# A change to a kernel

A Trainium2 kernel in raw Bass. Each change is traced through the code before it is run; then its result is given, and at the end why.

## The inputs

The reference program's inputs, by name, type and shape:

~~~text
x: float32 [4, 384, 64, 64]
L0_conv_ln_w: float32 [384]
L0_conv_ln_b: float32 [384]
L0_conv_in_proj_w: float32 [1536, 384]
L0_conv_conv_w: float32 [768, 1, 4]
L0_conv_conv_b: float32 [768]
L0_conv_x_proj_w: float32 [56, 768]
L0_conv_dt_w: float32 [768, 24]
L0_conv_dt_b: float32 [768]
L0_conv_A_log: float32 [768, 16]
L0_conv_D: float32 [768]
L0_conv_out_proj_w: float32 [384, 768]
L1_conv_qkv_w: float32 [1152, 384]
L1_conv_proj_w: float32 [384, 384]
L1_conv_proj_b: float32 [384]
~~~

## The kernel

This version passes the check below. Parts that the changes do not touch are left out, as marked.

~~~python
from contextlib import ExitStack
import numpy as np
import concourse.bass as bass
from concourse import mybir
F32 = mybir.dt.float32
F32R = mybir.dt.float32r
U32 = mybir.dt.uint32
HIGH_BITS = 0xFFFFF000
ALU = mybir.AluOpType
ACT = mybir.ActivationFunctionType
AX = mybir.AxisListType
P = 128
NBATCH, DIM, L = 4, 384, 4096
NJ = DIM // P
CH = 512
CPB = L // CH
NCH = NBATCH * CPB
DIN = 2 * DIM
ND = DIN // P
NS = 16
RANK = DIM // 16
NT = CH // P
HALO = 3
GROUP_PARTS = 4
# ... lines 25 to 57 stand in the diff
def build(nc, x, ln_w, ln_b, w_in, conv_w, conv_b, w_x, w_dt, dt_b, a_log, d_skip, w_out,
          w_q, w_k, w_v, w_p, proj_b, out):
    xc_d = nc.dram_tensor("xc_spill", (NCH + 1, P, ND, CH), F32).ap()
    z_d = nc.dram_tensor("z_spill", (NCH + 1, P, ND, CH), F32).ap()
    bc_d = nc.dram_tensor("bc_spill", (NCH + 1, 2 * NS, CH), F32).ap()
    x1_d = nc.dram_tensor("x1", (NCH + 1, P, NJ, CH), F32).ap()
    with ExitStack() as ctx:
        ident = ctx.enter_context(nc.sbuf_tensor("ident", [P, P], F32))
        quarter = ctx.enter_context(nc.sbuf_tensor("quarter", [P, P], F32))
        mean_w = ctx.enter_context(nc.sbuf_tensor("mean_w", [P, P], F32))
        eps_col = ctx.enter_context(nc.sbuf_tensor("eps_col", [P, 1], F32))
        stats = ctx.enter_context(nc.sbuf_tensor("stats", [P, (NCH + 1) * NJ * 6], F32))
        gsc = ctx.enter_context(nc.sbuf_tensor("gsc", [P, NCH], F32))
        gbi = ctx.enter_context(nc.sbuf_tensor("gbi", [P, NCH], F32))
        input_statistics(nc, x, ident, quarter, mean_w, eps_col, stats)
        group_affine(nc, "in", stats, quarter, eps_col, gsc, gbi)
        scan_layer(nc, x, ln_w, ln_b, w_in, conv_w, conv_b, w_x, w_dt, dt_b, a_log, d_skip, w_out,
                   xc_d, z_d, bc_d, x1_d, ident, mean_w, eps_col, stats, gsc, gbi)
        group_affine(nc, "mid", stats, quarter, eps_col, gsc, gbi)
        attention_layer(nc, x1_d, w_q, w_k, w_v, w_p, proj_b, out, ident, gsc, gbi)
def input_statistics(nc, x, ident, quarter, mean_w, eps_col, stats):
    RX = 4
    with ExitStack() as ctx:
# ... lines 81 to 92 left out
        def _(dve):
# ... lines 94 to 97 left out
            for g in range(NCH // RX):
                for r in range(RX):
                    dve.wait_ge(loaded[r], g * 16 + 16)
                    for j in range(NJ):
                        at = (g * RX + (r + 1)) * (NJ * 6) + j * 6
                        nc.vector.bn_stats(stats[:, at:at + 6], xt[:, r, j, :]).then_inc(done, 1)
# ... lines 104 to 119 left out
def group_affine(nc, tag, stats, quarter, eps_col, gsc, gbi):
    with ExitStack() as ctx:
# ... lines 122 to 134 left out
        def _(dve):
# ... lines 136 to 142 left out
            nc.vector.tensor_tensor(dev[:], mv[:, :, 0], pm[:, 0:NBATCH], ALU.subtract).then_inc(dv, 1)
            dve.wait_ge(dv, 6)
            nc.vector.tensor_tensor(sq[:], dev[:], dev[:], ALU.mult).then_inc(dv, 1)
            dve.wait_ge(dv, 7)
            nc.vector.tensor_tensor(sq[:], sq[:], mv[:, :, 1], ALU.add).then_inc(dv, 1)
            dve.wait_ge(ac, 2)
            nc.vector.scalar_tensor_tensor(out=bi[:], in0=pm[:, 0:NBATCH], scalar=-1.0, in1=rs[:],
                                           op0=ALU.mult, op1=ALU.mult).then_inc(dv, 1)
            dve.wait_ge(dv, 9)
            for dst, src in ((gsc, rs), (gbi, bi)):
                wide = src[:].rearrange("p (b o) -> p b o", o=1).to_broadcast([P, NBATCH, CPB])
                nc.vector.tensor_copy(dst[:].rearrange("p (b c) -> p b c", c=CPB), wide).then_inc(dv, 1)
# ... lines 155 to 162 left out
        def _(act):
            act.preload_act_table_set(EXP_LN)
            act.wait_ge(mm, 2)
            nc.scalar.activation(rs[:], pv[:, 0:NBATCH], ACT.Ln, bias=eps_col[:, 0:1]).then_inc(ac, 1)
            act.wait_ge(ac, 1)
            nc.scalar.activation(rs[:], rs[:], ACT.Exp, scale=-0.5).then_inc(ac, 1)
            act.wait_ge(ac, 2)
def scan_layer(nc, x, ln_w, ln_b, w_in, conv_w, conv_b, w_x, w_dt, dt_b, a_log, d_skip, w_out,
               xc_d, z_d, bc_d, x1_d, ident, mean_w, eps_col, stats, gsc, gbi):
    with ExitStack() as ctx:
        def sb(name, shape):
            return ctx.enter_context(nc.sbuf_tensor(name, shape, F32))
        def sem(name):
            return ctx.enter_context(nc.semaphore(name))
        win = sb("win", [P, NJ, 2 * DIN])
        wx = sb("wx", [P, ND, 64])
        wdt = sb("wdt", [RANK, DIN])
        wout = sb("wout", [P, ND, NJ, P])
        cw = sb("cw", [P, ND, TAPS])
        cdiag = sb("cdiag", [P, ND, TAPS, P])
        cb = sb("cb", [P, ND])
        dtb = sb("dtb", [P, ND])
        dsk = sb("dsk", [P, ND])
        neg_a = sb("neg_a", [P, ND, NS])
        lnw = sb("lnw", [P, NJ])
# ... lines 188 to 194 stand in the diff
        xc = sb("xc", [P, ND, CH])
        back = xc[:, 0:NJ, :]
        zt = sb("zt", [P, 2, CH])
        squares = [zt[:, 0, :], zt[:, 1, :], xb[:, 0, 0:CH]]
        xd = sb("xd", [64, CH])
# ... lines 200 to 204 left out
        bb = sb("bb", [P, NS, CH])
        cc = sb("cc", [P, NS, CH])
        dbx = sb("dbx", [P, RB, CH])
        h = sb("h", [P, RH, CH])
        hc_v = sb("hc_v", [P, RV, CH])
        hc_g = sb("hc_g", [P, RG, CH])
        state_v = sb("state_v", [P, ND, NDV])
        state_g = sb("state_g", [P, ND, NPL])
        yt_s = sb("yt_s", [P, CH])
        yg = sb("yg", [P, ND, CH])
        def bank(name):
            return ctx.enter_context(nc.psum_tensor(name, [P, 512], F32))
        p_da = [bank(f"p_da{r}") for r in range(RD)]
        p_yt = [bank("p_yt0"), bank("p_yt1")]
        p_g = [bank("p_g0"), bank("p_g1")]
        rstd = p_g[0][:]
# ... lines 221 to 226 left out
        s_hcv = sem("hc_dve")
        s_hcg = sem("hc_pool")
        s_hvf = sem("hc_dve_used")
        s_hgf = sem("hc_pool_used")
# ... lines 231 to 235 left out
        s_dt = sem("dt_done")
# ... lines 237 to 240 left out
        s_gate = sem("gated")
        s_om = sem("out_mm")
        s_res = sem("residual_done")
# ... lines 244 to 246 left out
        s_lnd = sem("ln_dve")
        s_im = sem("in_mm")
        s_iev = sem("in_copied")
# ... lines 250 to 252 left out
        s_xd = sem("xd_done")
# ... lines 254 to 263 left out
        block = ctx.enter_context(nc.Block())
        N_LOADS = 11
        N_PREP = 5 + 1 + NJ + ND * TAPS
        def chunks(eng, body):
            for b in range(NBATCH):
# ... lines 269 to 276 stand in the diff
            for dst, src in ((win, w_in), (wx, w_x), (wdt, w_dt), (wout, w_out), (cw, conv_w), (cb, conv_b),
                             (dtb, dt_b), (dsk, d_skip), (neg_a, a_log), (lnw, ln_w), (lnb, ln_b)):
# ... lines 279 to 285 stand in the diff
                for k in range(2):
                    sp.wait_ge(s_xcs[k], i * 16 + 16)
                sp.dma_start(back, x[(i + (NCH - 1)) % NCH]).then_inc(s_rl, 16)
            def store_x1(i):
                sp.wait_ge(s_stat, i * NJ + NJ)
                sp.dma_start(x1_d[i], back).then_inc(s_os, 16)
# ... lines 292 to 295 left out
            def store_bc(q):
                sp.wait_ge(s_xd, q + 1)
                sp.dma_start(bc_d[q], xd[32:64, :]).then_inc(s_bcs, 16)
            def load_b(q, k):
                src = bc_d[q, 4 * k:4 * k + 4, :].rearrange("(o n) t -> o n t", o=1).to_broadcast([P, 4, CH])
                sp.dma_start(bb[:, 4 * k:4 * k + 4, :], src).then_inc(s_bl[k], 16)
            def load_c(q, k):
                src = bc_d[q, NS + 4 * k:NS + 4 * k + 4, :].rearrange("(o n) t -> o n t", o=1).to_broadcast([P, 4, CH])
                sp.dma_start(cc[:, 4 * k:4 * k + 4, :], src).then_inc(s_cl[k], 16)
            def load_xj(i, d):
                m = i * ND + d
                sp.wait_ge(s_dx, m + C_ONE)
                sp.wait_ge(s_u, m + C_ONE)
                if d % 2 == 0:
                    sp.wait_ge(s_xcs[d // 2], i * 16 + 16)
                sp.dma_start(xj[:], xc_d[i, :, d, :]).then_inc(s_xjl, 16)
            def load_zj(i, d):
                m = i * ND + d
                sp.wait_ge(s_gate, m + 1 + C_ONE)
# ... lines 315 to 323 stand in the diff
            sp.wait_ge(s_bcs, 16)
            for k in range(4):
                load_b(0, k)
                load_c(0, k)
            def body(i, kind, b):
                if kind == "image":
                    return
                q = i + 1
# ... lines 332 to 352 stand in the diff
                            load_b(q, k)
                            v = i * (ND * NDV) + 5 * NDV + sum(n < 4 * k + 4 for n in BY_DVE) + C_HCV
                            g = i * (ND * NPL) + 5 * NPL + sum(n < 4 * k + 4 for n in BY_POOL) + RH
                            sp.wait_ge(s_hcv, v)
                            sp.wait_ge(s_hcg, g)
# ... lines 358 to 361 left out
            load_residual(NCH)
            store_x1(NCH)
            sp.wait_ge(s_xl, (NCH + 2) * 16)
            sp.wait_ge(s_os, (NCH + 1) * 16)
            for s in s_xcs + s_zs + s_bl + s_cl:
                sp.wait_ge(s, (NCH + 1) * 16)
            sp.wait_ge(s_xjl, (NCH * ND + 1) * 16)
            sp.wait_ge(s_zjl, NCH * ND * 16 + C_ONE)
        @block.scalar
        def _(act):
            act.sem_inc(s_exp, NS)
            act.sem_inc(s_dx, C_ONE)
            act.sem_inc(s_yts, C_ONE)
            act.sem_inc(s_stv, C_STV)
            act.preload_act_table_set(EXP_LN)
            def scale(q, j):
                if j == 0:
                    act.wait_ge(s_xl, q * 16 + 16)
                at = slice(q % NCH, q % NCH + 1)
                nc.scalar.activation(xs[:, j, :], xs[:, j, :], ACT.Identity, scale=gsc[:, at],
                                     bias=gbi[:, at]).then_inc(s_lna, 1)
            def square(q, j):
                act.wait_ge(s_lnd, q * 6 + j + 1)
                if j == 0:
                    act.wait_ge(s_zs[2], q * 16)
                    act.wait_ge(s_im, q * 18)
                nc.scalar.activation(squares[j], xs[:, j, :], ACT.Square).then_inc(s_lna, 1)
            def ln_rstd(q):
                act.wait_ge(s_lnm, q * 2 + 2)
                nc.scalar.activation(rstd, rstd, ACT.Ln, bias=eps_col[:, 0:1]).then_inc(s_lna, 1)
            def exp_rstd(q):
                act.wait_ge(s_lna, q * 8 + 7)
                nc.scalar.activation(rstd, rstd, ACT.Exp, scale=-0.5).then_inc(s_lna, 1)
# ... lines 395 to 401 stand in the diff
                    nc.scalar.activation(xb[:, t % 2, 0:HALO], before, ACT.Copy).then_inc(s_head, 1)
                    nc.scalar.activation(xb[:, t % 2, HALO:], src[:], ACT.Identity, bias=in_b[:, t:t + 1])
                    act.wait_ge(s_head, q * ND + t + 1)
                    nc.scalar.activation(halo[:, t, :], src[:, CH - HALO:], ACT.Identity,
                                         bias=in_b[:, t:t + 1]).then_inc(s_iev, 1)
                elif part < 4:
# ... lines 408 to 412 left out
                    nc.scalar.activation(xc[:, t, :], src[:], ACT.Identity, bias=cb[:, t:t + 1]).then_inc(s_iev, 1)
                else:
                    if t > 0 and t % 2 == 0:
                        act.wait_ge(s_zs[t // 2 - 1], q * 16 + 16)
                    nc.scalar.activation(zt[:, t % 2, :], src[:], ACT.Identity,
                                         bias=in_b[:, ND + t:ND + t + 1]).then_inc(s_iev, 1)
            def silu(q, k):
                act.wait_ge(s_iev, q * 18 + 6 * k + 4)
                nc.scalar.activation(xc[:, 2 * k:2 * k + 2, :], xc[:, 2 * k:2 * k + 2, :], ACT.Silu).then_inc(s_si, 1)
                act.wait_ge(s_iev, q * 18 + 6 * k + 6)
                nc.scalar.activation(zt[:], zt[:], ACT.Silu).then_inc(s_si, 1)
                act.preload_act_table_set(EXP_LN)
            def copy_xd(q):
                act.wait_ge(s_xm, q + 1)
                act.wait_ge(s_bcs, q * 16)
                act.wait_ge(s_dtm, q * ND)
                nc.scalar.activation(xd[:], p_g[1][0:64, :], ACT.Copy).then_inc(s_xd, 1)
            def softplus(i, d):
                m = i * ND + d
# ... lines 432 to 438 stand in the diff
                act.wait_ge(s_xjl, m * 16 + 16)
                act.wait_ge(s_dxu, m)
                nc.scalar.activation(dx[:], xj[:], ACT.Copy, scale=dsk[:, d:d + 1]).then_inc(s_dx, 1)
            def copy_y(i, d):
                m = i * ND + d
                act.wait_ge(s_hvf, m * NDV + RV)
                act.wait_ge(s_hgf, m * NPL + RG)
                act.wait_ge(s_yb, m + C_ONE)
                nc.scalar.activation(yt_s[:], p_yt[(d + 1) % 2][:], ACT.Copy).then_inc(s_yts, 1)
            def decay(i, d, n):
                m, before = i * ND + d, (n - RD) % NS
                if n == 0:
                    act.wait_ge(s_dt, m + 1)
                if before in BY_DVE:
                    act.wait_ge(s_stv, m * NDV + BY_DVE.index(before) + 1 - (NDV if n < RD else 0) + C_STV)
                else:
                    act.wait_ge(s_scan, m * NS + n - RD + 1 + C_SCAN)
                nc.scalar.activation(p_da[n % RD][:], dt[:, d % 2, :], ACT.Exp, scale=neg_a[:, d, n:n + 1])\
                    .then_inc(s_exp, 1)
            def keep_state(i, d, n):
                m, k = i * ND + d, BY_DVE.index(n)
                act.wait_ge(s_hcv, m * NDV + k + 1 + C_HCV)
                nc.scalar.activation(state_v[:, d, k:k + 1], p_da[n % RD][:, CH - 1:CH], ACT.Copy).then_inc(s_stv, 1)
            for j in range(NJ):
                scale(0, j)
            act.wait_ge(s_w, 16 * N_LOADS)
            nc.scalar.activation(neg_a[:], neg_a[:], ACT.Exp).then_inc(s_prepa, 1)
            for j in range(NJ):
                square(0, j)
            act.wait_ge(s_prepm, 1)
            nc.scalar.activation(in_b[:], p_yt[0][:, 0:2 * ND], ACT.Copy).then_inc(s_prepa, 1)
            ln_rstd(0)
            exp_rstd(0)
            act.wait_ge(s_prepa, 2)
            act.wait_ge(s_prep, N_PREP)
            for k in range(18):
                copy_in(0, k, True)
# ... lines 476 to 481 stand in the diff
                decay(0, 0, n)
            def body(i, kind, b):
                if kind == "image":
                    return
                q = i + 1
                for d in range(ND):
                    after = (i, d + 1) if d < ND - 1 else (q, 0)
                    for n in range(NS):
                        if n in BY_DVE:
                            keep_state(i, d, n)
                        if n < NS - RD:
                            decay(i, d, n + RD)
                        else:
                            decay(*after, n + RD - NS)
                        if n == COPY_Y_AT:
                            copy_y(i, d)
                        if n == SOFTPLUS_AT:
                            softplus(*after)
# ... lines 500 to 509 stand in the diff
                            exp_rstd(q)
# ... lines 511 to 517 stand in the diff
            chunks(act, body)
            copy_y(NCH, 0)
        @block.vector
        def _(dve):
            dve.sem_inc(s_scan, C_SCAN)
            dve.sem_inc(s_hcv, C_HCV)
            dve.sem_inc(s_res, C_RES)
            dve.sem_inc(s_gate, C_ONE)
            dve.sem_inc(s_stg, C_ONE)
            nc.vector.memset(p_yt[1][:], 0.0).then_inc(s_prep, 1)
            nc.vector.memset(zj[:], 0.0).then_inc(s_prep, 1)
            nc.vector.memset(yg[:], 0.0).then_inc(s_prep, 1)
            nc.vector.memset(halo[:], 0.0).then_inc(s_prep, 1)
            nc.vector.memset(none[:], 0.0).then_inc(s_prep, 1)
# ... lines 532 to 543 stand in the diff
                dve.wait_ge(s_zjl, m * 16 + C_ONE)
                if d == 1:
                    dve.wait_ge(s_om, i * NJ + NJ)
                nc.vector.tensor_tensor(yg[:, e, :], zj[:], p_yt[(d + 1) % 2][:], ALU.mult).then_inc(s_gate, 1)
            def residual(i, j):
# ... lines 549 to 555 stand in the diff
            def scan(i, d, n):
                m, e = i * ND + d, (i * ND + d) * NS + n
                psum = p_da[n % RD][:]
                dve.wait_ge(s_exp, e + 1 + NS)
                dve.wait_ge(s_dbx, e + 1 + C_DBX)
                if n in BY_DVE:
                    k = BY_DVE.index(n)
                    dve.wait_ge(s_stv, m * NDV - ND * NDV + k + 1 + C_STV)
                    nc.vector.tensor_tensor_scan(psum, psum, dbx[:, n % RB, :], state_v[:, d, k:k + 1],
                                                 ALU.mult, ALU.add).then_inc(s_scan, 1)
                else:
                    k = BY_POOL.index(n)
                    dve.wait_ge(s_hcg, m * NPL + k + 1)
                    dve.wait_ge(s_stg, m * (NPL // RH) + k // RH + C_ONE)
                    nc.vector.tensor_tensor_scan(h[:, k % RH, :], psum, dbx[:, n % RB, :], state_g[:, d, k:k + 1],
                                                 ALU.mult, ALU.add).then_inc(s_scan, 1)
            def times_c(i, d, n):
                m, k = i * ND + d, BY_DVE.index(n)
                dve.wait_ge(s_scan, m * NS + n + 1 + C_SCAN)
                dve.wait_ge(s_hvf, m * NDV + k + 1)
                if d == 0 and n == min(k for k in BY_DVE if k // 4 == n // 4):
                    dve.wait_ge(s_cl[n // 4], i * 16 + 16)
                nc.vector.tensor_tensor(hc_v[:, (d * NDV + k) % RV, :], cc[:, n, :], p_da[n % RD][:], ALU.mult)\
                    .then_inc(s_hcv, 1)
            def keep_state(i, d, k):
                n = BY_POOL[k * RH + RH - 1]
                dve.wait_ge(s_scan, (i * ND + d) * NS + n + 1 + C_SCAN)
                nc.vector.tensor_reduce(state_g[:, d, k * RH:(k + 1) * RH], h[:, :, CH - 1:CH], AX.X, ALU.max)\
                    .then_inc(s_stg, 1)
            for j in range(NJ):
                centre(0, j)
            dve.wait_ge(s_w, 16 * N_LOADS)
            dve.wait_ge(s_prepa, 1)
            nc.vector.tensor_scalar(neg_a[:], neg_a[:], -1.0, None, ALU.mult).then_inc(s_prep, 1)
            for t in range(ND):
                for k in range(TAPS):
                    nc.vector.tensor_scalar(cdiag[:, t, k, :], ident[:], cw[:, t, k:k + 1], None, ALU.mult)\
                        .then_inc(s_prep, 1)
            dve.wait_ge(s_prepm, 1)
            for j in range(NJ):
                nc.vector.tensor_scalar(win[:, j, :], win[:, j, :], lnw[:, j:j + 1], None, ALU.mult)\
# ... lines 597 to 600 left out
            def body(i, kind, b):
                if kind == "image":
                    dve.wait_ge(s_stg, i * (ND * NPL // RH) + C_ONE)
                    dve.wait_ge(s_stv, i * (ND * NDV) + C_STV)
                    dve.wait_ge(s_scan, i * (ND * NS) + C_SCAN)
# ... lines 606 to 610 left out
                for d in range(ND):
                    for n in range(NS):
# ... lines 613 to 615 left out
                        if n == NS - 1 and n in BY_DVE:
                            times_c(i, d, n)
                        if n in BY_POOL and BY_POOL.index(n) % RH == RH - 1:
                            keep_state(i, d, BY_POOL.index(n) // RH)
# ... lines 620 to 629 stand in the diff
                            statistics(i, RESIDUAL_AT.index(g - 1))
            chunks(dve, body)
            gate(NCH, 0)
            for j in range(NJ):
                residual(NCH, j)
                statistics(NCH, j)
        @block.gpsimd
        def _(pool):
            pool.sem_inc(s_dbx, C_DBX)
            pool.sem_inc(s_u, C_ONE)
            pool.sem_inc(s_hcg, RH)
            def dt_x(i, d):
                m, r = i * ND + d, d % 2
                pool.wait_ge(s_dt, m + 1)
                pool.wait_ge(s_xjl, m * 16 + 16)
                pool.wait_ge(s_dbx, m * NS)
                nc.gpsimd.tensor_tensor(u[:, r, :], dt[:, r, :], xj[:], ALU.mult).then_inc(s_u, 1)
            def times_b(i, d, n):
                m = i * ND + d
                if n == 0:
                    pool.wait_ge(s_u, m + 1 + C_ONE)
                if d == 0 and n % 4 == 0:
                    pool.wait_ge(s_bl[n // 4], i * 16 + 16)
                pool.wait_ge(s_scan, m * NS + n - RB + 1 + C_SCAN)
                nc.gpsimd.tensor_tensor(dbx[:, n % RB, :], u[:, d % 2, :], bb[:, n, :], ALU.mult)\
                    .then_inc(s_dbx, 1)
            def times_c(i, d, n):
                m, k = i * ND + d, BY_POOL.index(n)
                pool.wait_ge(s_scan, m * NS + n + 1 + C_SCAN)
                pool.wait_ge(s_hgf, m * NPL + k + 1)
                if d == 0 and n == min(k for k in BY_POOL if k // 4 == n // 4):
                    pool.wait_ge(s_cl[n // 4], i * 16 + 16)
                nc.gpsimd.tensor_tensor(hc_g[:, (d * NPL + k) % RG, :], h[:, k % RH, :], cc[:, n, :], ALU.mult)\
                    .then_inc(s_hcg, 1)
            pool.wait_ge(s_w, 16 * N_LOADS)
            dt_x(0, 0)
            def body(i, kind, b):
                if kind == "image":
                    return
                for d in range(ND):
                    for n in range(NS):
                        times_b(i, d, n)
                        if n >= LAG and n - LAG in BY_POOL:
                            times_c(i, d, n - LAG)
                        if n == DT_X_AT:
                            dt_x(*((i, d + 1) if d < ND - 1 else (i + 1, 0)))
            chunks(pool, body)
        @block.tensor
        def _(pe):
            pe.sem_inc(s_hvf, RV)
            pe.sem_inc(s_hgf, RG)
# ... lines 681 to 765 stand in the diff
                last.then_inc(s_dxu, 1)
            def add_state(i, d, n):
                m = i * ND + d
                if n in BY_DVE:
                    k = BY_DVE.index(n)
                    pe.wait_ge(s_hcv, m * NDV + k + 1 + C_HCV)
                    product, used = hc_v[:, (d * NDV + k) % RV, :], s_hvf
                else:
                    k = BY_POOL.index(n)
                    pe.wait_ge(s_hcg, m * NPL + k + 1 + RH)
                    product, used = hc_g[:, (d * NPL + k) % RG, :], s_hgf
                for b in range(NT):
                    last = nc.tensor.matmul(p_yt[d % 2][:, b * P:(b + 1) * P], product[:, b * P:(b + 1) * P],
                                            ident[:], start=False, stop=n == NS - 1,
                                            is_transpose=True, skip_group_check=True)
                last.then_inc(used, 1)
            def turn_back(i, d):
                m = i * ND + d
                pe.wait_ge(s_yts, m + 1 + C_ONE)
                for b in range(NT):
                    last = nc.tensor.matmul(p_yt[(d + 1) % 2][:, b * P:(b + 1) * P], yt_s[:, b * P:(b + 1) * P],
                                            ident[:], start=True, stop=True, is_transpose=True)
                last.then_inc(s_yb, 1)
            mean(0)
            pe.wait_ge(s_w, 16 * N_LOADS)
            for t in range(2 * ND):
                for j in range(NJ):
# ... lines 793 to 807 stand in the diff
                q = i + 1
                for d in range(ND):
                    add_skip(i, d)
                    for n in range(NS):
# ... lines 812 to 819 stand in the diff
                                    out_step(i, j, t)
# ... lines 821 to 835 stand in the diff
                            add_state(i, d - 1, n - LAG_V + NS)
                        if n >= LAG_G and n - LAG_G in BY_POOL:
                            add_state(i, d, n - LAG_G)
                        if n < LAG_G and d > 0 and n - LAG_G + NS in BY_POOL:
                            add_state(i, d - 1, n - LAG_G + NS)
                for n in range(NS):
                    if n in BY_POOL and n >= NS - LAG_G:
                        add_state(i, ND - 1, n)
                    if n in BY_DVE and n >= NS - LAG_V:
                        add_state(i, ND - 1, n)
            chunks(pe, body)
            turn_back(NCH, 0)
            for j in range(NJ):
                for t in range(ND):
                    out_step(NCH, j, t, prepares=False)
def attention_layer(nc, x1, w_q, w_k, w_v, w_p, proj_b, out, ident, gsc, gbi):
    with ExitStack() as ctx:
        def sb(name, shape):
            return ctx.enter_context(nc.sbuf_tensor(name, shape, F32))
        def sem(name):
            return ctx.enter_context(nc.semaphore(name))
        def bank(name, shape=(P, 512)):
            return ctx.enter_context(nc.psum_tensor(name, list(shape), F32))
# ... lines 859 to 871 left out
        xn = sb("axn", [P, 2, NJ, CH])
# ... lines 873 to 919 left out
        def _(sp):
            for dst, src in ((wq, w_q), (wk, w_k), (wv, w_v), (wp, w_p), (pb, proj_b)):
                sp.dma_start(dst[:], src).then_inc(s_w, 16)
            for s in s_os:
                sp.sem_inc(s, C_ATT)
            for r in range(2):
                sp.dma_start(xn[:, r], x1[r + 1]).then_inc(s_xl[r], 16)
            sp.dma_start(x1s[:, 0], x1[1]).then_inc(s_rl[0], 16)
            def body(g, half, r):
# ... lines 929 to 932 left out
                sp.dma_start(x1s[:, 1 - r], x1[(g + 1) % NCH + 1]).then_inc(s_rl[1 - r], 16)
                sp.wait_ge(s_xlo, g * NJ + NJ)
                sp.dma_start(xn[:, r], x1[(g + 2) % NCH + 1]).then_inc(s_xl[r], 16)
# ... lines 936 to 938 left out
            for r in range(2):
                sp.wait_ge(s_os[r], NCH // 2 * 16 + C_ATT)
                sp.wait_ge(s_xl[r], (NCH // 2 + 1) * 16)
            sp.wait_ge(s_rl[0], (NCH // 2 + 1) * 16)
        @block.scalar
        def _(act):
            act.sem_inc(s_ptc, C_ATT)
            def scale(g, r, loads):
                act.wait_ge(s_xl[r], loads)
                at = slice(g % NCH, g % NCH + 1)
                for j in range(NJ):
                    nc.scalar.activation(xn[:, r, j, :], xn[:, r, j, :], ACT.Identity, scale=gsc[:, at],
                                         bias=gbi[:, at]).then_inc(s_xn, 1)
# ... lines 952 to 956 left out
            def copy_qk(g, r, k):
# ... lines 958 to 960 left out
                dst = (qs if k < NU else ks)[:, r, k % NU, :]
                nc.scalar.activation(dst, p_d[k % 2][:], ACT.Copy).then_inc(s_qkc, 1)
            def copy_v(g, s):
# ... lines 964 to 966 left out
                for c in range(2):
                    src = p_v[64 * c:64 * c + 64, 0:DIM].rearrange("p (u a e) -> p u a e", a=2, e=HD)
                    nc.scalar.activation(vs[0:64, s % 2, c, :, 0:HD], src[:, :, 0, :], ACT.Copy).then_inc(s_vca, 1)
            def exps(g, s):
                w = g * NT + s
                act.wait_ge(s_dv, w * 7 + 4 + C_ATT)
                nc.scalar.activation(pr[:, s % 2], pr[:, s % 2], ACT.Exp, scale=HD ** -0.5).then_inc(s_ex, 1)
# ... lines 974 to 1009 left out
        def _(dve):
# ... lines 1011 to 1015 left out
            def copy_v(g, s):
                w = g * NT + s
                dve.wait_ge(s_vca, w * 2 + 2)
                for c in range(2):
                    src = p_v[64 * c:64 * c + 64, 0:DIM].rearrange("p (u a e) -> p u a e", a=2, e=HD)
                    nc.vector.tensor_copy(vs[64:128, s % 2, c, :, 0:HD], src[:, :, 1, :]).then_inc(s_vcd, 1)
            def maxima(g, s):
# ... lines 1023 to 1027 left out
                for a in range(2):
# ... lines 1029 to 1031 left out
                    nc.vector.tensor_tensor(pr[:, r, :, a, :], v, m, ALU.subtract).then_inc(s_dv, 1)
            def normalise(g, s):
                w, r = g * NT + s, s % 2
                dve.wait_ge(s_ex, w + 1)
                nc.vector.tensor_reduce(sm[:, r], pr[:, r], AX.X, ALU.add).then_inc(s_dv, 1)
                dve.wait_ge(s_dv, w * 7 + 5 + C_ATT)
                nc.vector.reciprocal(ri[:, r], sm[:, r]).then_inc(s_dv, 1)
                dve.wait_ge(s_dv, w * 7 + 6 + C_ATT)
                flat = pr[:, r].rearrange("p u a k -> p (u a) k")
                inv = ri[:, r].rearrange("p u (a o) -> p (u a) o", o=1).to_broadcast([P, HEADS, WIN])
                nc.vector.tensor_tensor(flat, flat, inv, ALU.mult).then_inc(s_dv, 1)
# ... lines 1043 to 1049 left out
            def add(g, half, r, j):
                dve.wait_ge(s_rl[r], half * 16 + 16)
                dve.wait_ge(s_pm, g * NJ + j + 1 + C_ATT)
                nc.vector.scalar_tensor_tensor(out=x1s[:, r, j, :], in0=p_d[j % 2][:], scalar=pb[:, j:j + 1],
                                               in1=x1s[:, r, j, :], op0=ALU.add, op1=ALU.add).then_inc(s_pd, 1)
# ... lines 1055 to 1095 left out
        def _(pe):
# ... lines 1097 to 1100 left out
            def project_qk(g, r, k):
# ... lines 1102 to 1109 left out
                for j in range(NJ):
                    for n, (w, v) in enumerate(((wh, xh), (wh, xl), (wl, xh))):
                        last = nc.tensor.matmul(p_d[k % 2][:], w[:, j, k % NU, :], v[:, r, j, :],
                                                start=j + n == 0, stop=j + n == NJ + 1)
                last.then_inc(s_qk, 1)
            def values(g, r, s):
# ... lines 1116 to 1118 left out
                for j in range(NJ):
                    for n, (v, w) in enumerate(((xh, wh), (xh, wl), (xl, wh))):
                        last = nc.tensor.matmul(p_v[:, 0:DIM], v[:, r, j, s * P:(s + 1) * P], w[:, j, :],
                                                start=j + n == 0, stop=j + n == NJ + 1)
                last.then_inc(s_vm, 1)
            def scores(g, r, s):
# ... lines 1125 to 1128 left out
                for a in range(2):
                    for uu in range(NU):
                        for c in range(2):
                            at = slice(s * P + c * WIN, s * P + (c + 1) * WIN)
                            last = nc.tensor.matmul(
# ... lines 1134 to 1136 left out
                last.then_inc(s_sm, 1)
            def turn(g, s):
# ... lines 1139 to 1141 left out
                for uu in range(NU):
                    last = nc.tensor.matmul(p_t[:, uu * P:(uu + 1) * P],
                                            pr[:, s % 2, uu].rearrange("p a k -> p (a k)"), ident[:],
                                            start=True, stop=True, is_transpose=True)
                last.then_inc(s_pt, 1)
            def weigh(g, s):
# ... lines 1148 to 1153 left out
                for a in range(2):
                    for uu in range(NU):
                        for c in range(2):
                            at = slice(uu * P + c * WIN, uu * P + (c + 1) * WIN)
                            last = nc.tensor.matmul(
                                p_o[a][64 * a:64 * a + 64, at], vs[64 * a:64 * a + 64, s % 2, c, uu, :],
                                pt[64 * a:64 * a + 64, uu, c * WIN:(c + 1) * WIN], start=True, stop=True)
                last.then_inc(s_om, 1)
            def project(g, r, j):
# ... lines 1163 to 1168 left out
                for uu in range(NU):
                    last = nc.tensor.matmul(p_d[j % 2][:], wp[:, uu, j, :], ot[:, r, uu, :],
                                            start=uu == 0, stop=uu == NU - 1)
                last.then_inc(s_pm, 1)
# ... lines 1173 to 1246 left out
~~~

## The check

Each version is built for the chip and then run in the instruction-level simulator with its race detector on. The run must end, and the outputs must be finite and agree with the reference within bounds. A version can fail by a data race, a semaphore race, a deadlock, NaN or inf, wrong values, a read of memory that it has not written, or a refusal by the build. The simulator fills memory that was never written with NaN and refuses most reads of bytes that still belong to an earlier tile.

## Change 1, to the kernel above

~~~diff
--- before.py
+++ after.py
@@ -25,33 +25,32 @@
 HEADS, HD, WIN = 8, DIM // 8, 64
 HP = 64
 NU = HEADS // 2
+NQ = DIM // P
 TAPS = HALO + 1
 BY_POOL = (0, 3, 6, 9, 12)
 BY_DVE = tuple(n for n in range(NS) if n not in BY_POOL)
 NDV, NPL = len(BY_DVE), len(BY_POOL)
 RB, RH, RD = 4, 5, 4
-RV, RG = 3, 3
-LAG, LAG_V, LAG_G = 3, 2, 4
-SCALE_AT, MEAN_AT, CENTRE_AT, SQUARE_AT = 0, 4, 5, 6
-VAR_AT, RSTD_AT, NORM_AT = 10, 11, 14
-RESIDUAL_AT = (13, 18, 21)
-IN_AT, IN_SLOTS, SILU_LATER = 22, 54, 1
-X_AT, COPY_X_AT, DT_FIRST_AT = (77, 78, 79), 80, 82
-DT_AT, SOFTPLUS_AT, DT_X_AT, SKIP_AT = 3, 4, 11, 10
-COPY_Y_AT, TURN_AT, GATE_AT = 2, 5, 7
+RV, RG = 5, 3
+LAG, LAG_V, LAG_G = 3, 2, 3
+OUT_BANK = (1, 1, 0)
+MEAN_AT, CENTRE_AT, SQUARE_AT = 2, (3, 7, 9), (7, 8, 9)
+VAR_AT, RSTD_AT, NORM_AT = 12, 11, (15, 16, 17)
+OUT_AT, OUT_SLOTS, RESIDUAL_AT = (9, 15, 19), (3, 1, 1), (14, 20, 23)
+IN_AT, IN_SLOTS = (20, 39, 57), (18, 18, 19)
+COPY_LATER, SILU_LATER = 2, (4, 2, 3)
+X_AT, COPY_X_AT, SCALE_AT = (80, 82, 83), 83, (87, 90, 92)
+COPY_Y_AT, TURN_AT, GATE_AT = 3, 4, 6
+DT_AT, SOFTPLUS_AT, SKIP_AT, DT_X_AT = 6, 6, 8, 15
 def out_at(j, t):
-    return (8 + 2 * t // 3, 14 + t // 2, 17 + t // 2)[j]
+    return OUT_AT[j] + OUT_SLOTS[j] * t // ND
 def steps_of(k):
     return TAPS if 2 <= k % 6 < 4 else NJ
 def step_at(k, j):
-    return IN_AT + IN_SLOTS * (sum(steps_of(n) for n in range(k)) + j) // sum(steps_of(n) for n in range(18))
+    third, before = k // 6, sum(steps_of(n) for n in range(k % 6)) + j
+    return IN_AT[third] + IN_SLOTS[third] * before // sum(steps_of(n) for n in range(6))
 def copy_at(k):
-    return step_at(k, steps_of(k) - 1)
-G_USES = sorted([("in", k) for k in range(18)] + [("dt", d) for d in range(3, ND)],
-                key=lambda use: (step_at(use[1], 0) if use[0] == "in" else (use[1] - 1) * NS + DT_AT, use[0] == "in"))
-G_BANK = {use: n % 2 for n, use in enumerate(G_USES)}
-G_USES = [("out", 0), ("out", 1), ("out", 2), ("dt", 2)] + G_USES + [("x", 0), ("dt", 0)]
-G_BANK.update({("out", 0): 1, ("out", 1): 1, ("out", 2): 0, ("dt", 2): 1, ("x", 0): 1, ("dt", 0): 0, ("dt", 1): 0})
+    return step_at(k, steps_of(k) - 1) + COPY_LATER
 EXP_LN = "natural_log_exp_and_others"
 C_SCAN, C_HCV, C_STV, C_DBX, C_RES, C_ONE = 4, 1, ND * NDV, NS, NJ, 1
 C_ATT = 8
@@ -188,7 +187,6 @@
         lnb = sb("lnb", [P, NJ])
         in_b = sb("in_b", [P, 2 * ND])
         xs = sb("xs", [P, NJ, CH])
-        xn = sb("xn", [P, NJ, CH])
         xb = sb("xb", [P, 2, HALO + CH])
         halo = sb("halo", [P, ND, HALO])
         none = sb("none", [P, HALO])
@@ -269,8 +267,6 @@
                 body(b * CPB, "image", b)
                 for c in range(CPB):
                     body(b * CPB + c, "last" if c == CPB - 1 else "chunk", b)
-        def dt_bank(d):
-            return p_g[G_BANK["dt", d]]
         @block.sync
         def _(sp):
             sp.dma_start(xs[:], x[0]).then_inc(s_xl, 16)
@@ -279,7 +275,7 @@
                 sp.dma_start(dst[:], src).then_inc(s_w, 16)
             sp.sem_inc(s_zjl, C_ONE)
             def load_x(q, at):
-                sp.wait_ge(s_lnd, q * 6)
+                sp.wait_ge(s_im, q * 18)
                 sp.dma_start(xs[:], x[at]).then_inc(s_xl, 16)
             def load_residual(i):
                 sp.wait_ge(s_xm, i + 1)
@@ -315,9 +311,9 @@
                 if d % 2 == 0:
                     sp.wait_ge(s_zs[d // 2], i * 16 + 16)
                 sp.dma_start(zj[:], z_d[i, :, d, :]).then_inc(s_zjl, 16)
-            load_x(1, 1)
             for k in range(3):
                 store_silu(0, k)
+            load_x(1, 1)
             sp.wait_ge(s_xcs[0], 16)
             sp.dma_start(xj[:], xc_d[0, :, 0, :]).then_inc(s_xjl, 16)
             store_bc(0)
@@ -332,21 +328,18 @@
                 for d in range(ND):
                     if d < ND - 1:
                         load_xj(i, d + 1)
-                    else:
-                        load_xj(q, 0)
                     if d == 0:
                         load_residual(i)
-                    if d == 1:
-                        load_x(q + 1, (q + 1) % NCH)
                     if d < ND - 1:
                         load_zj(i, d)
                     if d == 1:
                         store_x1(i)
                     if 2 <= d < 5:
                         store_silu(q, d - 2)
-                    if d == 4:
+                    if d == 5:
+                        load_xj(q, 0)
+                        load_x(q + 1, (q + 1) % NCH)
                         store_bc(q)
-                    if d == 5:
                         sp.wait_ge(s_bcs, q * 16 + 16)
                         for k in range(4):
                             sp.wait_ge(s_dbx, i * (ND * NS) + 5 * NS + 4 * k + 4 + C_DBX)
@@ -395,7 +388,7 @@
             def copy_in(q, k, fresh):
                 quad, part = k // 6, k % 6
                 t = 2 * quad + part % 2
-                src = p_g[G_BANK["in", k]]
+                src = p_g[1 - k % 2]
                 act.wait_ge(s_im, q * 18 + k + 1)
                 if part < 2:
                     before = none[:] if fresh else halo[:, t, :]
@@ -432,7 +425,7 @@
                 act.wait_ge(s_dtm, m + 1)
                 act.wait_ge(s_exp, m * NS)
                 act.wait_ge(s_u, m)
-                nc.scalar.activation(dt[:, d % 2, :], dt_bank(d)[:], ACT.Softplus, bias=dtb[:, d:d + 1]).then_inc(s_dt, 1)
+                nc.scalar.activation(dt[:, d % 2, :], p_yt[d % 2][:], ACT.Softplus, bias=dtb[:, d:d + 1]).then_inc(s_dt, 1)
                 act.preload_act_table_set(EXP_LN)
             def skip(i, d):
                 m = i * ND + d
@@ -476,6 +469,8 @@
                 if k % 6 == 5:
                     silu(0, k // 6)
             copy_xd(0)
+            for j in range(NJ):
+                scale(1, j)
             softplus(0, 0)
             skip(0, 0)
             for n in range(RD):
@@ -500,10 +495,10 @@
                         if n == SKIP_AT:
                             skip(*after)
                         g = d * NS + n
-                        if SCALE_AT <= g < SCALE_AT + NJ:
-                            scale(q, g - SCALE_AT)
-                        if SQUARE_AT <= g < SQUARE_AT + NJ:
-                            square(q, g - SQUARE_AT)
+                        if g in SCALE_AT:
+                            scale(q + 1, SCALE_AT.index(g))
+                        if g in SQUARE_AT:
+                            square(q, SQUARE_AT.index(g))
                         if g == RSTD_AT:
                             ln_rstd(q)
                         if g == RSTD_AT + 1:
@@ -511,7 +506,7 @@
                         for k in range(18):
                             if g == copy_at(k):
                                 copy_in(q, k, kind == "last")
-                            if k % 6 == 5 and g == copy_at(k) + SILU_LATER:
+                            if k % 6 == 5 and g == copy_at(k) + SILU_LATER[k // 6]:
                                 silu(q, k // 6)
                         if g == COPY_X_AT:
                             copy_xd(q)
@@ -532,12 +527,11 @@
             def centre(q, j):
                 if j == 0:
                     dve.wait_ge(s_lnm, q * 2 + 1)
-                nc.vector.tensor_tensor(xs[:, j, :], xs[:, j, :], p_g[1][:], ALU.subtract).then_inc(s_lnd, 1)
+                nc.vector.tensor_tensor(xs[:, j, :], xs[:, j, :], p_g[0][:], ALU.subtract).then_inc(s_lnd, 1)
             def normalise(q, j):
                 if j == 0:
                     dve.wait_ge(s_lna, q * 8 + 8)
-                    dve.wait_ge(s_im, q * 18)
-                nc.vector.tensor_tensor(xn[:, j, :], xs[:, j, :], rstd, ALU.mult).then_inc(s_lnd, 1)
+                nc.vector.tensor_tensor(xs[:, j, :], xs[:, j, :], rstd, ALU.mult).then_inc(s_lnd, 1)
             def gate(i, d):
                 m, e = i * ND + d, (d - 1) % ND
                 dve.wait_ge(s_yb, m + 1 + C_ONE)
@@ -549,7 +543,7 @@
                 dve.wait_ge(s_om, i * NJ + j + 1)
                 if j == 0:
                     dve.wait_ge(s_rl, i * 16 + 16)
-                nc.vector.tensor_tensor(back[:, j, :], back[:, j, :], p_g[G_BANK["out", j]][:], ALU.add).then_inc(s_res, 1)
+                nc.vector.tensor_tensor(back[:, j, :], back[:, j, :], p_g[OUT_BANK[j]][:], ALU.add).then_inc(s_res, 1)
             def statistics(i, j):
                 dve.wait_ge(s_res, i * NJ + j + 1 + C_RES)
                 nc.vector.bn_stats(stats[:, (i * NJ + j) * 6:(i * NJ + j) * 6 + 6], back[:, j, :]).then_inc(s_stat, 1)
@@ -620,10 +614,10 @@
                         if n == GATE_AT:
                             gate(i, d)
                         g = d * NS + n
-                        if CENTRE_AT <= g < CENTRE_AT + NJ:
-                            centre(q, g - CENTRE_AT)
-                        if NORM_AT <= g < NORM_AT + NJ:
-                            normalise(q, g - NORM_AT)
+                        if g in CENTRE_AT:
+                            centre(q, CENTRE_AT.index(g))
+                        if g in NORM_AT:
+                            normalise(q, NORM_AT.index(g))
                         if g in RESIDUAL_AT:
                             residual(i, RESIDUAL_AT.index(g))
                         if g - 1 in RESIDUAL_AT:
@@ -681,85 +675,66 @@
             pe.sem_inc(s_yb, C_ONE)
             def mean(q):
                 pe.wait_ge(s_lna, q * 8 + 3)
-                pe.wait_ge(s_xd, q)
+                pe.wait_ge(s_iev, q * 18)
                 for j in range(NJ):
-                    last = nc.tensor.matmul(p_g[1][:], mean_w[:], xs[:, j, :], start=j == 0, stop=j == NJ - 1)
+                    last = nc.tensor.matmul(p_g[0][:], mean_w[:], xs[:, j, :], start=j == 0, stop=j == NJ - 1)
                 last.then_inc(s_lnm, 1)
-            def variance(q, dts):
+            def variance(q):
                 pe.wait_ge(s_lna, q * 8 + 6)
-                pe.wait_ge(s_dt, dts)
                 for j in range(NJ):
                     last = nc.tensor.matmul(p_g[0][:], mean_w[:], squares[j], start=j == 0, stop=j == NJ - 1)
                 last.then_inc(s_lnm, 1)
-            def bank_free(use, q, alone=False):
-                bank = G_BANK[use]
-                before = [u for u in G_USES[:G_USES.index(use)] if G_BANK[u] == bank and (u[0] == "in" or not alone)]
-                if not before:
-                    return
-                kind, k = before[-1]
-                if kind == "in":
-                    pe.wait_ge(s_iev, q * 18 + k + 1)
-                elif kind == "dt":
-                    pe.wait_ge(s_dt, (q - 1) * ND + k + 1)
-                else:
-                    pe.wait_ge(s_res, (q - 1) * NJ + k + 1 + C_RES)
-            def in_step(q, k, j, alone=False):
+            def in_step(q, k, j):
                 part, t = k % 6, 2 * (k // 6) + k % 2
                 if j == 0:
                     if k == 0:
                         pe.wait_ge(s_lnd, q * 6 + 6)
-                    bank_free(("in", k), q, alone)
-                    if 2 <= part < 4:
+                    if k >= 2:
                         pe.wait_ge(s_iev, q * 18 + k - 1)
-                dst = p_g[G_BANK["in", k]][:]
+                    elif q > 0:
+                        pe.wait_ge(s_res, (q - 1) * NJ + k + 2 + C_RES)
+                dst = p_g[1 - k % 2][:]
                 if 2 <= part < 4:
                     last = nc.tensor.matmul(dst, cdiag[:, t, j, :], xb[:, t % 2, j:j + CH],
                                             start=j == 0, stop=j == TAPS - 1)
                 else:
                     at = (t + ND * (part >= 4)) * P
-                    last = nc.tensor.matmul(dst, win[:, j, at:at + P], xn[:, j, :], start=j == 0, stop=j == NJ - 1)
+                    last = nc.tensor.matmul(dst, win[:, j, at:at + P], xs[:, j, :], start=j == 0, stop=j == NJ - 1)
                 if j == steps_of(k) - 1:
                     last.then_inc(s_im, 1)
-            def project_x(q, third, alone=False):
+            def project_x(q, third):
                 if third == 0:
-                    bank_free(("x", 0), q, alone)
+                    pe.wait_ge(s_iev, q * 18 + 17)
                 pe.wait_ge(s_si, q * 6 + 2 * third + 1)
                 for t in range(third * 2, third * 2 + 2):
                     last = nc.tensor.matmul(p_g[1][0:64, :], wx[:, t, :], xc[:, t, :], start=t == 0, stop=t == ND - 1)
                 if third == 2:
                     last.then_inc(s_xm, 1)
-            def project_dt(i, d, alone=False):
+            def project_dt(i, d):
                 m = i * ND + d
                 if d == 0:
                     pe.wait_ge(s_xd, i + 1)
-                    bank_free(("dt", 0), i, alone)
-                elif d == 1:
-                    pe.wait_ge(s_dt, m)
-                else:
-                    bank_free(("dt", d), i + 1)
-                nc.tensor.matmul(dt_bank(d)[:], wdt[:, d * P:(d + 1) * P], xd[0:RANK, :], start=True, stop=True)\
+                pe.wait_ge(s_gate, m + C_ONE)
+                nc.tensor.matmul(p_yt[d % 2][:], wdt[:, d * P:(d + 1) * P], xd[0:RANK, :], start=True, stop=True)\
                     .then_inc(s_dtm, 1)
             def out_step(i, j, t, prepares=True):
                 if t == 0 and j == 0:
                     pe.wait_ge(s_gate, i * ND + 1 + C_ONE)
-                    if prepares:
-                        pe.wait_ge(s_lnd, i * 6 + 9)
-                    else:
-                        pe.wait_ge(s_xd, i + 1)
+                    pe.wait_ge(s_xd, i + 1)
                 elif t == 0 and j == 1:
                     pe.wait_ge(s_res, i * NJ + 1 + C_RES)
                 elif t == 0 and prepares:
                     pe.wait_ge(s_lnd, i * 6 + 12)
                 elif t == 0:
-                    pe.wait_ge(s_dt, i * ND + 1)
-                last = nc.tensor.matmul(p_g[G_BANK["out", j]][:], wout[:, t, j, :], yg[:, t, :],
+                    pe.wait_ge(s_iev, i * 18 + 18)
+                last = nc.tensor.matmul(p_g[OUT_BANK[j]][:], wout[:, t, j, :], yg[:, t, :],
                                         start=t == 0, stop=t == ND - 1)
                 if t == ND - 1:
                     last.then_inc(s_om, 1)
             def add_skip(i, d):
                 m = i * ND + d
                 pe.wait_ge(s_dx, m + 1 + C_ONE)
-                pe.wait_ge(s_gate, m + C_ONE)
+                pe.wait_ge(s_dt, m + 1)
                 for b in range(NT):
                     last = nc.tensor.matmul(p_yt[d % 2][:, b * P:(b + 1) * P], dx[:, b * P:(b + 1) * P], ident[:],
                                             start=b == 0, stop=False, is_transpose=True, skip_group_check=True)
@@ -793,15 +768,15 @@
                     last = nc.tensor.matmul(p_yt[0][:, t:t + 1], win[:, j, t * P:(t + 1) * P], lnb[:, j:j + 1],
                                             start=j == 0, stop=j == NJ - 1)
             last.then_inc(s_prepm, 1)
-            variance(0, 0)
+            variance(0)
             pe.wait_ge(s_prepa, 2)
             pe.wait_ge(s_prep, N_PREP)
             for k in range(18):
                 for j in range(steps_of(k)):
-                    in_step(0, k, j, alone=True)
+                    in_step(0, k, j)
             for third in range(3):
-                project_x(0, third, alone=True)
-            project_dt(0, 0, alone=True)
+                project_x(0, third)
+            project_dt(0, 0)
             def body(i, kind, b):
                 if kind == "image":
                     return
@@ -812,8 +787,8 @@
                         g = d * NS + n
                         if n == TURN_AT:
                             turn_back(i, d)
-                        if n == DT_AT and d < ND - 1:
-                            project_dt(i, d + 1)
+                        if n == DT_AT:
+                            project_dt(*((i, d + 1) if d < ND - 1 else (q, 0)))
                         for j in range(NJ):
                             for t in range(ND):
                                 if g == out_at(j, t):
@@ -821,15 +796,13 @@
                         if g == MEAN_AT:
                             mean(q)
                         if g == VAR_AT:
-                            variance(q, i * ND + 2)
+                            variance(q)
                         for k in range(18):
                             for j in range(steps_of(k)):
                                 if g == step_at(k, j):
                                     in_step(q, k, j)
                         if g in X_AT:
                             project_x(q, X_AT.index(g))
-                        if g == DT_FIRST_AT:
-                            project_dt(q, 0)
                         if n >= LAG_V and n - LAG_V in BY_DVE:
                             add_state(i, d, n - LAG_V)
                         if n < LAG_V and d > 0 and n - LAG_V + NS in BY_DVE:
~~~

### Trace

1. The diff in order.
 - Constants: RV 3→5, LAG_G 4→3, new placement tables, OUT_BANK, and G_BANK removed. These touch hc_v, s_hvf, p_g and the slots of many steps.
 - xn is removed and normalise works in place on xs. load_x waits on s_im and moves later. scale runs one chunk ahead.
 - SP: load_xj(q, 0) moves to d == 5, with load_x and store_bc beside it.
 - ACT: copy_in reads p_g[1 - k % 2], and softplus reads p_yt[d % 2].
 - DVE: centre reads p_g[0], and residual reads OUT_BANK.
 - PE: mean moves to p_g[0]. variance loses its s_dt wait, bank_free goes, project_dt goes into p_yt, and add_skip waits on s_dt.

2. xs. Is it overwritten while in use? load_x(q+1) waits `s_im >= (q+1)*18`, which is every in_step of chunks 0..q. For q=1 that is 36. normalise waits `s_lna >= q*8+8`, which is after the squares and the exp. The count of 8 per chunk is 3 scale, 3 square, ln and exp, and ACT issues scale(q+1) at g 87, 90 and 92, after exp at 12. Loads number 2 + NCH, which matches the final `(NCH + 2) * 16`. scale(33) takes column 1. This is ordered. SBUF shrinks: xn frees 6144 bytes and hc_v gains 4096.

3. p_g[0]. mean(q) at g 2 waits `s_iev >= q*18`, so k=17 (odd, bank 0) is copied out. variance waits for q*8+6; each square waits for its centre, so the reads of the mean are done. out j=2 at g 19 waits `s_lnd >= i*6+12`, the end of normalise. in_step(q,1) waits `s_res >= i*NJ + 3 + C_RES`, which is residual 2. Closed by those waits.

4. p_g[1]. project_x waits q*18+17, so k=16 is copied. out j=0 waits s_xd i+1. out j=1 waits for residual 0. in_step(q,0) waits i*NJ+2+C_RES, residual 1. For k >= 2, `s_iev >= q*18+k-1` covers the copy of k-2, which had the same bank and, for the convolutions, the xb contents. Ordered.

5. p_yt. project_dt for m waits `s_gate >= m + C_ONE`, so the gate of step m-1 is done, and with it turn_back and copy_y on that bank. For (0,1) that is gate(0,0) reading the zeroed p_yt[1]. softplus waits s_dtm m+1, and add_skip waits s_dt m+1 before clearing the bank with start at b == 0. The older states of step m-2 finish on PE at n < 3, ahead of DT_AT 6. Closed.

6. Can the placement deadlock?
 - ACT ln_rstd at g 11 needs PE variance at g 12. Before it PE needs products only up to n=8, whose decays ACT issued by n=4.
 - in_step(q,1) starts at 20+18*3//20 = 22 and waits for residual 2 at DVE g 23. DVE reaches that after gate(i,1), whose turn_back PE issued at g 20 and whose outputs were done at g 19. ACT's softplus at g 22 needs project_dt, which PE issues before in_step.
 - silu(q,2) is at 77+3 = 80, and project_x starts there.
 - SP's d == 4 store blocks until g 80, but xj(i,5) and z(i,4) are already issued.
 - scale at 87 follows a load that needs only s_im, complete after g 75.
 No cycle appears.

7. LAG_G = 3. Pool state 12 is now added at n=15 of its own d. The tail loop covers n >= 13, where BY_POOL has nothing. States 14 and 15 still come from LAG_V, so each state is added once and stop falls on n=15. RG stays 3, and ND*NPL = 30 is a multiple of 3, so the hc_g ring is continuous across chunks.

8. RV = 5. Does the hc_v ring stay continuous? The slot is `(d * NDV + k) % RV`, which restarts with each chunk, while the wait `s_hvf >= m * NDV + k + 1` counts m over all chunks. NDV = 11, so a chunk has 66 products. Under RV = 3, 66 % 3 = 0 and the numbering continues. Under RV = 5, 66 % 5 = 1.
 - First trips, i=0, d=0: k=0..4 use slots 0..4, and k=5 uses slot 0 with s_hvf >= 6. The initial 5 plus one add covers product 0. Correct.
 - Middle, d=3, k=0: 33 % 5 = 3. The previous user is product 28, and s_hvf >= 34 means 29 adds, including 28. Correct.
 - Last, d=5, k=10: product 65, 65 % 5 = slot 0.
 - Next chunk, i=1, d=0, k=0: product 66, slot 0 again. The wait is s_hvf >= 67, so 62 adds, products 0..61. Product 65's add is not covered.

9. Does another edge order PE's add_state(0,5,15), which reads hc_v slot 0, before DVE's times_c(1,0,1), which writes it?
 - times_c also waits s_scan (DVE's own) and s_cl[0]. SP issues that load after waits on products (s_hcv, s_hcg) of d=5, not on adds.
 - The scan waits s_exp, whose decay(1,0,1) ACT issues at d=5, n=13. It depends on softplus(1,0), fed by PE's project_dt at n=6 of d=5, which is earlier than the add.
 - s_dbx comes from Pool, gated by s_bl, s_u and scans. s_stv asks for the state of product 0 of the previous chunk. s_hcg for scan(1,0,0) reaches back five Pool products.
 - copy_y(1,0), which does wait for all the adds, is at ACT n=3. Decays 0 to 3 were issued in the previous d, so scan 1 and its product do not depend on it.
 - The image branch concerns only batch starts, and its printed waits are s_stg, s_stv and s_scan, none from PE adds.
 Nothing orders the two. The Trainium skill's overview says the engines run in parallel and synchronise only through semaphores, so the engines' usual pace gives no order. The suspicion stands.

10. Does the same hole recur? Chunk 1 restarts at slot 0 again, so every chunk boundary has product k=0 colliding with the previous chunk's k=10. Product k=1 takes slot 1, last used by product 61, and its wait covers 62: sound.

11. Weighing. The in-place xs, the p_g sharing and dt in p_yt all close, and the slot placement shows no deadlock. The one fault is the hc_v ring at the chunk boundary: a DVE write unordered with PE's read of the same bytes, on every schedule. Whether values actually change depends on timing, but a race detector should report the missing order first. The forecast is a data race on hc_v slot 0 at the first chunk boundary.

Verdict before the run: it fails with a data race (chance of passing: 4 in 100).

### Result

The version failed with a data race.

~~~text
RaceCondition: Single-core race (core 0)
WRITE(hc_v) without proper synchronization with prior op READ(hc_v) which is PE instruction #636, but this WRITE is only synchronized with PE instructions through #615.
Prior Instruction I-51455 :  PE Matmult wait:S[hc_dve]>=67 out=[dt.float32@p_yt1_set:[[512, 128], [1, 128]]] in=[dt.float32@ident_set:[[128, 128], [1, 128]], dt.float32@hc_v_set:[[2560, 128], [1, 128]]] start_tensor_calc=False stop_tensor_calc=True is_transpose=True tile_size=(128, 128) tile_position=(0, 0) 
Current Instruction I-19634 : DVE TensorTensor wait:S[c_loaded0]>=32 out=[dt.float32@hc_v_set:[[2560, 128], [1, 512]]] in=[dt.float32@cc_set+512:[[8192, 128], [1, 512]], dt.float32@p_da1_set:[[512, 128], [1, 512]]] op=AluOpType.mult  update:S[hc_dve]++1
~~~

## Trying a fix

Step 8 found it. PE instruction #636, with hc_dve >= 67, adds product 65 from slot 0. The DVE write, with c_loaded0 >= 32 and cc_set+512, is chunk 1's product 66. Both slot indices must count products over all chunks, as s_hvf does; hc_g still divides evenly.

~~~diff
--- before.py
+++ after.py
@@ -570,5 +570,5 @@
                 if d == 0 and n == min(k for k in BY_DVE if k // 4 == n // 4):
                     dve.wait_ge(s_cl[n // 4], i * 16 + 16)
-                nc.vector.tensor_tensor(hc_v[:, (d * NDV + k) % RV, :], cc[:, n, :], p_da[n % RD][:], ALU.mult)\
+                nc.vector.tensor_tensor(hc_v[:, (m * NDV + k) % RV, :], cc[:, n, :], p_da[n % RD][:], ALU.mult)\
                     .then_inc(s_hcv, 1)
             def keep_state(i, d, k):
@@ -745,5 +745,5 @@
                     k = BY_DVE.index(n)
                     pe.wait_ge(s_hcv, m * NDV + k + 1 + C_HCV)
-                    product, used = hc_v[:, (d * NDV + k) % RV, :], s_hvf
+                    product, used = hc_v[:, (m * NDV + k) % RV, :], s_hvf
                 else:
                     k = BY_POOL.index(n)
~~~

Product 66 now takes slot 1, last used by product 61, and s_hvf >= 67 means 62 adds, through product 61. Every product then reuses the slot of the one five earlier, which its wait covers. Writer and reader use the same index. No wait, count or buffer size changes, so no new deadlock is expected. The main risk is a second fault of the large change that this race, at the first chunk boundary, has hidden. Chance of passing: 90 in 100.

The patched version passed the check.

The check passes, so the race is gone and nothing that it hid fails there; on a chip the patched version was not run. It cures the fault, keeps depth five and gives up nothing. Two words go too far. "Both slot indices must count products over all chunks": a depth that divides 66, such as 3, orders the restarting index too. "Every product then reuses": the first five reuse none. No other printed ring needs mending.

## Why change 1 failed

A slot index that restarts agrees with a guard that counts over all chunks only if the depth divides the products of a chunk. Under RV = 3 it did: product 66 reused product 63's slot, and its guard covered 63.

A chip is exposed too: the Trainium skill's overview says engines synchronise only through semaphores and calls unsynced access a real hazard. Whether bytes change depends on timing (not run).

The trace in hindsight. The forecast was right, and by the real cause. Step 8 decided it. Step 9 then searched the other waits, and the message confirms that none orders the pair.

Step 1 is false in "load_xj(q, 0) moves to d == 5": it stood in the `else` of `if d < ND - 1`, so already at d = 5. What moved there are `load_x`, from d == 1, and `store_bc`, from d == 4.

Step 6 is false in "a load that needs only s_im": SP runs in program order, and ahead of that `load_x` stand `store_silu(q, 2)`, which by step 6 itself blocks until g 80, and `load_xj(q, 0)`, with its waits on `s_dx`, `s_u` and `s_xcs[0]`. ACT, DVE and Pool reach what those need before `scale` at 87, so the conclusion of no deadlock stands.

Step 9 rests partly on SP and DVE lines left out. The result settles that doubt for the first boundary; step 10's recurrence at later boundaries follows from the arithmetic, as the failing run stopped at the first. The same lines in the patched version pass, which supports the closures in steps 2 to 7 for the simulator.

To carry over. When a ring's depth changes, check that the slot index and its semaphore guard count the same thing across the outer loop: if the index restarts, the uses per outer trip (here 66) must be a multiple of the new depth, unless another wait orders the first writes of a trip after the last reads of the one before.
